# A change to a kernel

A Trainium2 kernel in Tile for eight cores. Each change is traced through the code before it is run; then its result is given, and at the end why.

## The inputs

From the reference program:

~~~python
kernel_name = 'mk_perceiver_d1_seqx_r4_5e67eb'
~~~

The reference program's inputs, by name, type and shape, before any split over the cores:

~~~text
x: bfloat16 [1, 128, 256]
ctx_1024: bfloat16 [1, 12544, 256]
L0_xattn_Wq: bfloat16 [256, 1024]
L0_xattn_Wk: bfloat16 [256, 1024]
L0_xattn_Wv: bfloat16 [256, 1024]
L0_xattn_Wo: bfloat16 [1024, 256]
L0_attn_W_qkv: bfloat16 [768, 256]
L0_attn_proj: bfloat16 [16, 16, 128]
L0_attn_W_out: bfloat16 [256, 256]
L0_attn_b_out: bfloat16 [256]
L0_ffn_gate_w: bfloat16 [16, 256]
L0_ffn_w1: bfloat16 [16, 256, 1024]
L0_ffn_w2: bfloat16 [16, 1024, 256]
~~~

## The kernel

This version passes the check below. Parts that the changes do not touch are left out, as marked.

~~~python
import concourse.bass as bass
from concourse import mybir
BF = mybir.dt.bfloat16
F32 = mybir.dt.float32
ALU = mybir.AluOpType
ACT = mybir.ActivationFunctionType
ENG = mybir.EngineType
MESH = ("core_a", "core_b", "hbm")
GROUPS = [list(range(8))]
NT = 12
E1 = 65
SAFE = (70.0 / 0.125) ** 2
def input_shard_spec():
    return {
        "L0_attn_proj": (MESH, None, None),
        "L0_ffn_w1": (MESH, None, None),
        "L0_ffn_w2": (MESH, None, None),
    }
def kernel(tc, ins, outs):
    nc = tc.nc
    x_d = ins["x"]
    ctx_d = ins["ctx_1024"]
    out_d = outs[0]
    pid = nc.partition_id()
    with tc.sbuf_pool(name="const", bufs=1) as cp, tc.sbuf_pool(name="work", bufs=1) as wp:
        x_sb = cp.tile([128, 256], BF, name="x_sb")
        nc.sync.dma_start(out=x_sb[:], in_=x_d[0])
        nc.scalar.preload_act_table_set("natural_log_exp_and_others")
        ctx_sb = cp.tile([128, NT + 1, 256], BF, name="ctx_sb")
        wq_sb = cp.tile([128, 4, 64], BF, name="wq_sb")
        wko = cp.tile([128, 4, 64], BF, name="wko")
        wk_sb = cp.tile([128, 2, 1024], BF, name="wk_sb")
        wv_sb = cp.tile([128, 2, 1024], BF, name="wv_sb")
        wk_src = ins["L0_xattn_Wk"].rearrange("(c p) n -> p c n", p=128)
        wv_src = ins["L0_xattn_Wv"].rearrange("(c p) n -> p c n", p=128)
        def load_ctx(eng, t, n, row):
            eng.dma_start(out=ctx_sb[:, t:t + n, :],
                          in_=ctx_d[0, bass.ds(row, 128 * n), :].rearrange("(t p) d -> p t d", p=128))
# ... lines 39 to 47 left out
        eps = cp.tile([128, 1], F32, name="eps")
        nc.vector.memset(eps[:], 1e-5)
        lneps = cp.tile([128, 1], F32, name="lneps")
        nc.vector.memset(lneps[:], -18.420680743952367)
        warm = cp.tile([128, 512], BF, name="warm")
        nc.vector.memset(warm[:], 0.0)
        ones = cp.tile([128, 128], BF, name="ones")
        nc.vector.memset(ones[:], 1.0)
        n2 = cp.tile([128, NT + 1], F32, name="n2")
        sc = cp.tile([128, NT + 1], F32, name="sc")
        qn_all = cp.tile([128, 8, 1], F32, name="qn_all")
        fl_all = cp.tile([128, 8, 1], F32, name="fl_all")
        flag = cp.tile([1, 1], mybir.dt.int32, name="flag")
        ident = cp.tile([128, 128], BF, name="ident")
# ... lines 62 to 64 left out
        v_sb = cp.tile([128, NT, 2, 8, E1], BF, name="v_sb")
        nc.vector.memset(v_sb[:, :, :, :, 64:65], 1.0)
        kT = cp.tile([128, 2, 4, NT * 128], BF, name="kT")
        q_x = cp.tile([128, 2, 256], BF, name="q_x")
        wkx = cp.tile([128, 2, 2, 128], BF, name="wkx")
        wvx = cp.tile([128, 2, 2, 128], BF, name="wvx")
        vx_sb = cp.tile([128, 4, E1], BF, name="vx_sb")
        nc.vector.memset(vx_sb[:, :, 64:65], 1.0)
        xfull = cp.tile([128, 2, 8, E1], BF, name="xfull")
        wqk16 = cp.tile([16, 4, 256], BF, name="wqk16")
        wvg = cp.tile([48, 256], BF, name="wvg")
        proj_sb = cp.tile([16, 2, 128], BF, name="proj_sb")
        wout_sb = cp.tile([128, 2, 256], BF, name="wout_sb")
        bout_sb = cp.tile([1, 256], BF, name="bout_sb")
        boutT = cp.tile([128, 2, 1], BF, name="boutT")
        wo_sb = cp.tile([128, 8, 256], BF, name="wo_sb")
        w1_sb = cp.tile([128, 2, 2, 1024], BF, name="w1_sb")
        w2_sb = cp.tile([128, 2, 8, 256], BF, name="w2_sb")
        tri = cp.tile([128, 128], BF, name="tri")
        iota_e = cp.tile([128, 16], mybir.dt.uint32, name="iota_e")
        eoff = cp.tile([1, 16], BF, name="eoff")
        ones_row = cp.tile([1, 128], BF, name="ones_row")
        slot = cp.tile([128, 16, 32], F32, name="slot")
        slotT = cp.tile([64, 8], F32, name="slotT")
        slot_own = cp.tile([128, 2, 10], F32, name="slot_own")
        v1 = cp.tile([128, 2, 17], BF, name="v1")
        eo = cp.tile([64, 256], BF, name="eo")
        eo_all = cp.tile([64, 8, 256], BF, name="eo_all")
        def own_cols(w, i, n):
            return w[:].rearrange("p c (h f) -> p c h f", h=2)[:, :, :, bass.ds(i * n, n)]
        def late_loads(after):
            for w in (wqk16, wk_sb, wv_sb):
# ... lines 97 to 122 left out
        def late_constants():
# ... lines 124 to 126 left out
            nc.gpsimd.iota(iota_e[:], pattern=[[1, 16]], base=0, channel_multiplier=0)
            nc.gpsimd.iota(eoff[:], pattern=[[128, 16]], base=0, channel_multiplier=0, allow_small_or_imprecise_dtypes=True)
            nc.gpsimd.memset(ones_row[:], 1.0)
            nc.gpsimd.memset(slot[:], -1.0)
            nc.gpsimd.iota(slot[:, :, 0:10], pattern=[[128, 16], [1, 10]], base=1, channel_multiplier=0,
                           allow_small_or_imprecise_dtypes=True)
            nc.gpsimd.tensor_copy(out=slot_own[:], in_=slot[:, bass.ds(pid * 2, 2), 0:10])
            nc.gpsimd.memset(eo_all[:], 0.0)
            nc.gpsimd.memset(slotT[:], -1.0)
            for e in range(2):
                nc.gpsimd.iota(slotT[32 * e:32 * e + 10, :], pattern=[[256, 8]], base=128 * e + 1, channel_multiplier=1,
                               allow_small_or_imprecise_dtypes=True)
        def rstd_of(src, name, st=None):
            if st is None:
                st = wp.tile([128, 6], F32, name=name + "_st", tag=name + "_st")
                nc.vector.bn_stats(out=st[:], in_=src)
            mv = wp.tile([128, 2], F32, name=name + "_mv", tag=name + "_mv")
            nc.vector.bn_aggr(out=mv[:], in_=st[:])
            lnv = wp.tile([128, 1], F32, name=name + "_ln", tag=name + "_ln")
            nc.scalar.activation(out=lnv[:], in_=mv[:, 1:2], func=ACT.Ln, bias=eps[:])
            rstd = wp.tile([128, 1], F32, name=name + "_rs", tag=name + "_rs")
            nc.scalar.activation(out=rstd[:], in_=lnv[:], func=ACT.Exp, scale=-0.5)
            return mv, rstd, lnv
        ctxT = cp.tile([128, 2, (NT + 1) * 128], BF, name="ctxT")
        q_all = [cp.tile([128, 8, 128], BF, name=f"q_all{h}") for h in range(2)]
        wall = cp.tile([128, 2, 544], BF, name="wall")
        gateT = cp.tile([128, 2, 16], BF, name="gateT")
        woutT = cp.tile([128, 2, 256], BF, name="woutT")
        wgT = cp.tile([128, 2, 16], BF, name="wgT")
        bg = cp.tile([1, 16], BF, name="bg")
        recv = [wp.tile([128, 8, E1], BF, name=f"recv{h}") for h in range(2)]
        part = [wp.tile([128, 8, E1], BF, name=f"part{h}") for h in range(2)]
        o_sb = wp.tile([128, 2, 64], BF, name="o_sb")
        oT = wp.tile([128, 128], BF, name="oT")
        oT_all = wp.tile([128, 8, 128], BF, name="oT_all")
        def exchange(dst, src, **kw):
            with tc.collective(replica_groups=GROUPS, shared_outs=[dst], sems=1) as cc:
                inc = cc.remote_dma_broadcast_einops(dst, src, remote_sem=cc.sems[0], **kw)
                cc.wait_inc(cc.sems[0], inc, acquire=[dst])
        with tc.psum_pool(name="pa", bufs=1) as pa, tc.manual_schedule(engines={ENG.PE, ENG.DVE, ENG.Activation, ENG.Pool, ENG.SP}):
            with tc.psum_pool(name="ps", bufs=1) as ps:
                def dummy(n):
                    wps = pa.tile([128, 512], F32, name="wps", tag="u", bufs=2)
                    for _ in range(n):
                        nc.tensor.matmul(wps[:], lhsT=warm[:, 0:128], rhs=warm[:], start=True, stop=True)
                def ctx_transpose(t0, n, act=False, tag="u"):
                    ct_ps = pa.tile([128, 2, 512], BF, name="ct_ps", tag=tag, bufs=2 if tag == "u" else 1)
                    for j in range(n):
                        for c in range(2):
                            nc.tensor.transpose(ct_ps[:, c, 128 * j:128 * j + 128], ctx_sb[:, t0 + j, 128 * c:128 * c + 128], ident[:])
                    if act:
                        nc.scalar.copy(out=ctxT[:, :, 128 * t0:128 * (t0 + n)], in_=ct_ps[:, :, 0:128 * n])
                    else:
                        nc.vector.tensor_copy(out=ctxT[:, :, 128 * t0:128 * (t0 + n)], in_=ct_ps[:, :, 0:128 * n])
                def evacuate(dst, src, act):
                    if act:
                        nc.scalar.copy(out=dst, in_=src)
                    else:
                        nc.vector.tensor_copy(out=dst, in_=src)
                def k_cols(i, h):
                    return lambda c: wk_sb[:, c, 512 * h + 128 * i:512 * h + 128 * i + 128]
                def k_pair(i, h, g):
                    k_ps = ps.tile([128, 2, 512], F32, name="kk_ps", tag="S", bufs=2)
                    for j in range(2):
                        for c in range(2):
                            nc.tensor.matmul(k_ps[:, j, :], lhsT=k_cols(i + j, h)(c), rhs=ctxT[:, c, 512 * g:512 * g + 512],
                                             start=c == 0, stop=c == 1)
                    for j in range(2):
                        evacuate(kT[:, h, i + j, 512 * g:512 * g + 512], k_ps[:, j, :], j == 0)
                def k_unit(i, h, g, act):
                    k_ps = pa.tile([128, 512], F32, name="k_ps", tag="u", bufs=2)
                    for c in range(2):
                        nc.tensor.matmul(k_ps[:], lhsT=k_cols(i, h)(c), rhs=ctxT[:, c, 512 * g:512 * g + 512], start=c == 0, stop=c == 1)
                    evacuate(kT[:, h, i, 512 * g:512 * g + 512], k_ps[:], act)
                def v_unit(t, h, act):
                    v_ps = pa.tile([128, 512], F32, name="v_ps", tag="u", bufs=2)
                    for c in range(2):
                        nc.tensor.matmul(v_ps[:], lhsT=ctxT[:, c, 128 * t:128 * t + 128], rhs=wv_sb[:, c, 512 * h:512 * h + 512],
                                         start=c == 0, stop=c == 1)
                    evacuate(v_sb[:, t, h, :, 0:64], v_ps[:].rearrange("p (r d) -> p r d", r=8), act)
                k_units = [(i, h, g) for h in range(2) for g in range(NT // 4) for i in range(4)][4:]
                v_units = [(t, h) for h in range(2) for t in range(NT)]
                def next_k(act=False):
                    if k_units:
                        k_unit(*k_units.pop(0), act)
                def next_v(act=False):
                    if v_units:
                        v_unit(*v_units.pop(0), act)
                def norms(t0, t1):
                    for t in range(t0, t1):
                        nsq = wp.tile([128, 256], BF, name="nsq", tag="nsq", bufs=2)
                        nc.scalar.activation(out=nsq[:], in_=ctx_sb[:, t, :], func=ACT.Square, accum_out=n2[:, t:t + 1])
                ok = wp.tile([128, NT + 1], F32, name="ok")
                qm2 = wp.tile([128, 1], F32, name="qm2")
                def scales(t0, t1):
                    nc.vector.tensor_scalar(out=ok[:, t0:t1], in0=n2[:, t0:t1], scalar1=qm2[:], scalar2=SAFE, op0=ALU.mult, op1=ALU.is_lt)
                    nc.vector.tensor_scalar(out=sc[:, t0:t1], in0=ok[:, t0:t1], scalar1=0.125, scalar2=None, op0=ALU.mult)
                mv, rstd, _ = rstd_of(x_sb[:], "ln1")
                xn = wp.tile([128, 256], BF, name="xn")
                nc.vector.tensor_scalar(out=xn[:], in0=x_sb[:], scalar1=mv[:, 0:1], scalar2=rstd[:], op0=ALU.subtract, op1=ALU.mult)
                dummy(7)
                tp = pa.tile([128, 2, 128], BF, name="tp", tag="acc0")
                for c in range(2):
                    nc.tensor.transpose(tp[:, c, :], xn[:].rearrange("p (k c) -> p c k", c=2)[:, c, :], ident[:])
                xnT = wp.tile([128, 2, 128], BF, name="xnT")
                nc.vector.tensor_copy(out=xnT[:], in_=tp[:])
                dummy(2)
                q_ps = pa.tile([128, 2, 128], F32, name="q_ps", tag="acc0")
# ... lines 235 to 239 left out
                q_own = wp.tile([128, 2, 128], BF, name="q_own")
                nc.vector.tensor_copy(out=q_own[:], in_=q_ps[:])
                norms(0, 2)
                ctx_transpose(0, 2, True)
                wkt_ps = pa.tile([128, 2, 128], BF, name="wkt_ps", tag="acc1")
                for c in range(2):
                    nc.tensor.transpose(wkt_ps[:, c, :], wko[:, 2 * c:2 * c + 2, :].rearrange("p h d -> p (h d)"), ident[:])
                wkT = wp.tile([128, 2, 128], BF, name="wkT")
                nc.vector.tensor_copy(out=wkT[:], in_=wkt_ps[:])
                ctx_transpose(2, 2)
                qt_own = wp.tile([128, 2, 2, 128], BF, name="qt_own")
                sq = wp.tile([128, 2, 2, 128], BF, name="sq")
                qt_ps = [pa.tile([128, 2, 128], F32, name="qt_ps", tag=f"acc{h}") for h in range(2)]
                for h in range(2):
                    for c in range(2):
                        nc.tensor.matmul(qt_ps[h][:, c, :], lhsT=wkT[64 * h:64 * h + 64, c, :],
                                         rhs=q_own[64 * h:64 * h + 64, h, :], start=True, stop=True)
                    nc.scalar.activation(out=sq[:, h], in_=qt_ps[h][:], func=ACT.Square)
                k_pair(0, 0, 0)
                qn_ps = pa.tile([128, 2, 128], F32, name="qn_ps", tag="u", bufs=2)
                for c in range(2):
                    nc.tensor.matmul(qn_ps[:], lhsT=ones[:], rhs=sq[:, :, c, :], start=c == 0, stop=c == 1)
                qn = wp.tile([128, 1], F32, name="qn")
                nc.vector.tensor_reduce(out=qn[:], in_=qn_ps[:].rearrange("p h l -> p (h l)"), axis=mybir.AxisListType.X, op=ALU.max)
                norms(2, 4)
                k_pair(2, 0, 0)
                with tc.collective(replica_groups=GROUPS, shared_outs=[q_all[0][:], q_all[1][:], qn_all[:]], sems=3) as cc:
                    incs = [cc.remote_dma_broadcast_einops(q_all[h][:], q_own[:, h, :], remote_sem=cc.sems[h], repeat="R p f -> S p R f")
                            for h in range(2)]
                    incs.append(cc.remote_dma_broadcast_einops(qn_all[:], qn[:], remote_sem=cc.sems[2], repeat="R p f -> S p R f"))
                    for i, t in enumerate((q_all[0], q_all[1], qn_all)):
                        cc.wait_inc(cc.sems[i], incs[i], acquire=[t[:]])
                late_loads(q_all[1][0:1, 0, 0:1])
                late_constants()
                next_v()
                nc.vector.tensor_reduce(out=qm2[:], in_=qn_all[:].rearrange("p r f -> p (r f)"), axis=mybir.AxisListType.X, op=ALU.max)
                scales(0, 4)
                for h in range(2):
                    nc.vector.tensor_copy(out=qt_own[:, h], in_=qt_ps[h][:])
                wqc = wp.tile([16, 4, 256], BF, name="wqc")
                wvc = wp.tile([48, 256], BF, name="wvc")
                sm = wp.tile([48, 6], F32, name="sm")
                wc = wp.tile([48, 6], F32, name="wc")
                def prep0():
                    nc.vector.tensor_reduce(out=sm[:, 4:5], in_=wvg[:], axis=mybir.AxisListType.X, op=ALU.add)
                    for i in range(4):
                        nc.vector.tensor_reduce(out=sm[0:16, i:i + 1], in_=wqk16[:, i, :], axis=mybir.AxisListType.X, op=ALU.add)
                    nc.vector.tensor_scalar(out=wc[0:16, 0:4], in0=sm[0:16, 0:4], scalar1=1.0 / 256, scalar2=None, op0=ALU.mult)
                    nc.vector.tensor_scalar(out=wc[:, 4:5], in0=sm[:, 4:5], scalar1=1.0 / 256, scalar2=None, op0=ALU.mult)
                    for i in range(4):
                        nc.gpsimd.tensor_scalar(out=wqc[:, i, :], in0=wqk16[:, i, :], scalar1=wc[0:16, i:i + 1], scalar2=None, op0=ALU.subtract)
                    nc.gpsimd.tensor_scalar(out=wvc[:], in0=wvg[:], scalar1=wc[:, 4:5], scalar2=None, op0=ALU.subtract)
                def av(acc, t, h, p_sb):
                    for r in range(8):
                        o = 512 * (r % 2) + 128 * (r // 2)
                        nc.tensor.matmul(acc[r // 4][:, (r % 4) * E1:(r % 4 + 1) * E1], lhsT=p_sb[:, o:o + 128],
                                         rhs=v_sb[:, t, h, r, :], start=(t == 0 and r % 4 == 0), stop=(t == NT - 1),
                                         skip_group_check=True)
                def score(t, h, split=False):
                    p_sb = wp.tile([128, 1024], BF, name="p_sb", tag="p_sb", bufs=5)
                    s_ps = ps.tile([128, 2, 512], F32, name="s_ps", tag="S", bufs=2)
                    banks = [s_ps[:, g, :] for g in range(2)]
                    for r in range(8):
                        i, g = divmod(r, 2)
                        nc.tensor.matmul(banks[g][:, 128 * i:128 * i + 128], lhsT=kT[64 * g:64 * g + 64, h, i, 128 * t:128 * t + 128],
                                         rhs=q_all[h][64 * g:64 * g + 64, r, :], start=True, stop=True, skip_group_check=True)
                    if split:
                        for g in range(2):
                            nc.scalar.activation(out=p_sb[:, 512 * g:512 * g + 512], in_=banks[g], func=ACT.Exp, scale=sc[:, t:t + 1])
                    else:
                        nc.scalar.activation(out=p_sb[:], in_=s_ps[:].rearrange("p a b -> p (a b)"), func=ACT.Exp, scale=sc[:, t:t + 1])
                    return p_sb
                def extra_kv():
                    vx_ps = pa.tile([128, 256], F32, name="vx_ps", tag="u", bufs=2)
                    for c in range(2):
                        nc.tensor.matmul(vx_ps[:], lhsT=ctxT[:, c, 128 * NT:128 * NT + 128], rhs=wvx[:, c].rearrange("p h f -> p (h f)"),
                                         start=c == 0, stop=c == 1)
                    nc.vector.tensor_copy(out=vx_sb[:, :, 0:64], in_=vx_ps[:].rearrange("p (h d) -> p h d", h=4))
                    kx_ps = pa.tile([128, 2, 128], F32, name="kx_ps", tag="u", bufs=2)
                    for h in range(2):
                        for c in range(2):
                            nc.tensor.matmul(kx_ps[:, h, :], lhsT=wkx[:, c, h, :], rhs=ctxT[:, c, 128 * NT:128 * NT + 128], start=c == 0, stop=c == 1)
                    kx = wp.tile([128, 2, 128], BF, name="kx")
                    nc.vector.tensor_copy(out=kx[:], in_=kx_ps[:])
                    return kx
                def extra_scores(kx):
                    sx_ps = pa.tile([128, 2, 2, 128], F32, name="sx_ps", tag="u", bufs=2)
                    for h in range(2):
                        nc.tensor.matmul(sx_ps[:, h], lhsT=kx[:, h, :], rhs=q_x[:, h, :], start=True, stop=True)
                    px = wp.tile([128, 2, 2, 128], BF, name="px")
                    nc.scalar.activation(out=px[:].rearrange("p h r l -> p (h r l)"), in_=sx_ps[:].rearrange("p h r l -> p (h r l)"), func=ACT.Exp,
                                         scale=sc[:, NT:NT + 1])
                    return px
                def extra_av(px):
                    ax_ps = pa.tile([128, 2, 2, E1], F32, name="ax_ps", tag="u", bufs=2)
                    for h in range(2):
                        for r in range(2):
                            nc.tensor.matmul(ax_ps[:, h, r, :], lhsT=px[:, h, r, :], rhs=vx_sb[:, 2 * h + r, :], start=True, stop=True)
                    nc.vector.tensor_copy(out=xfull[:, :, bass.ds(quad * 2, 2), :], in_=ax_ps[:])
                def normalise(h, o):
                    rden = wp.tile([128, 1], F32, name="rden", tag="rden", bufs=2)
                    nc.vector.reciprocal(out=rden[:], in_=o[:, 64:65])
                    nc.vector.tensor_scalar(out=o_sb[:, h, :], in0=o[:, 0:64], scalar1=rden[:], scalar2=None, op0=ALU.mult)
                def merge(h):
                    o_ps = pa.tile([128, E1], F32, name="o_ps", tag="u", bufs=2)
                    for r in range(8):
                        nc.tensor.matmul(o_ps[:], lhsT=ident[:], rhs=recv[h][:, r, :], start=r == 0, stop=r == 7)
                    normalise(h, o_ps[:])
                def safety_flag():
                    okr = wp.tile([128, 1], BF, name="okr")
                    nc.vector.tensor_reduce(out=okr[:], in_=fl_all[:].rearrange("p r f -> p (r f)"), axis=mybir.AxisListType.X, op=ALU.min)
                    fl_ps = pa.tile([1, 1], F32, name="fl_ps", tag="u", bufs=2)
                    nc.tensor.matmul(fl_ps[:], lhsT=okr[:], rhs=ones[:, 0:1], start=True, stop=True)
                    nc.vector.tensor_scalar(out=flag[:], in0=fl_ps[:], scalar1=127.5, scalar2=None, op0=ALU.is_lt)
                def head_out(h):
                    w = slice(64 * h, 64 * h + 64)
                    ot_ps = pa.tile([128, 128], BF, name="ot_ps", tag="u", bufs=2)
                    if h == 0:
                        nc.tensor.transpose(ot_ps[0:64, :], o_sb[:, 0, :], ident[:])
                    else:
                        nc.tensor.transpose(ot_ps[:], o_sb[:].rearrange("p h d -> p (h d)"), ident[:])
                    nc.vector.tensor_copy(out=oT[w, :], in_=ot_ps[w, :])
                    exchange(oT_all[w], oT[w, :], repeat="R p f -> S p R f")
                def flush(h, acc):
                    for b in range(2):
                        dst = part[h][:, 4 * b:4 * b + 4, :]
                        src = acc[b][:].rearrange("p (r e) -> p r e", r=4)
                        if h == 0:
                            nc.vector.tensor_tensor(out=dst, in0=src, in1=xfull[:, 0, 4 * b:4 * b + 4, :], op=ALU.add)
                        elif b == 0:
                            nc.vector.tensor_copy(out=dst, in_=src)
                        else:
                            nc.scalar.copy(out=dst, in_=src)
                    exchange(recv[h][:], part[h][:], rearrange="R p S f -> S p R f")
                accs = [[pa.tile([128, 4 * E1], F32, name=f"acc{b}", tag=f"acc{b}") for b in range(2)], None]
                pend = []
                for i in range(NT):
                    h, t = divmod(2 * i, NT)
                    p_sb = [score(t, h), score(t + 1, h, i == NT - 1)]
                    if i == NT // 2 + 1:
                        accs[1] = [pa.tile([128, 4 * E1], F32, name=f"accb{b}", tag="acc%d" % b) for b in range(2)]
                    if i == NT - 1:
                        for b in range(2):
                            nc.tensor.matmul(accs[1][b][:], lhsT=ident[:], rhs=xfull[:, 1, 4 * b:4 * b + 4, :].rearrange("p r e -> p (r e)"),
                                             start=False, stop=False, skip_group_check=True)
                    if i == 0:
                        ctx_transpose(4, 4, tag="acc0")
                        ctx_transpose(8, 4, tag="acc0")
                        ctx_transpose(12, 1, tag="acc1")
                    units = "k" * (2 if i < 10 else 0) + "v" * (1 if i == NT - 1 else 2)
                    units = {"kkvv": "vkvk"}.get(units, units)
                    n = 0
                    for u in units[:2]:
                        next_k() if u == "k" else next_v()
                        n += 1
                    for a in pend:
                        av(accs[a[1]], *a)
                    if i == NT // 2:
                        flush(0, accs[0])
                    pend = [(t, h, p_sb[0]), (t + 1, h, p_sb[1])]
                    for u in units[2:]:
                        next_k() if u == "k" else next_v()
                    for t0, t1 in {1: [(4, 6)], 2: [(6, 8), (12, 13)], 3: [(8, 10)], 4: [(10, 12)]}.get(i + 1, []):
                        norms(t0, t1)
                    if i == 3:
                        kx = extra_kv()
                    if i == 4:
                        px = extra_scores(kx)
                    if i == 5:
                        extra_av(px)
                    for t0, t1 in {0: [(4, 6)], 1: [(6, 8), (12, 13)], 2: [(8, 10)], 3: [(10, 12)]}.get(i, []):
                        scales(t0, t1)
                    if i == 3:
                        okm = wp.tile([128, 1], F32, name="okm")
                        nc.vector.tensor_reduce(out=okm[:], in_=ok[:], axis=mybir.AxisListType.X, op=ALU.min)
                        exchange(fl_all[:], okm[:], repeat="R p f -> S p R f")
                    if i == 7:
                        prep0()
                    if i == 8:
                        merge(0)
                    if i == 9:
                        head_out(0)
                    if i == 10:
                        safety_flag()
                assert not v_units and not k_units, (v_units, k_units)
                for a in pend:
                    av(accs[1], *a)
                flush(1, accs[1])
            with tc.psum_pool(name="pt", bufs=1) as pt:
                d_ps = pt.tile([128, 512], F32, name="d_ps")
                warming = [True]
                def dummy(n, w=512):
                    for _ in range(n if warming[0] else 0):
                        nc.tensor.matmul(d_ps[:, 0:w], lhsT=warm[:, 0:128], rhs=warm[:, 0:w], start=True, stop=True)
                def project():
                    for r in range(8):
                        y_mm(oT_all[:, r, :], wo_sb[:, r, :], stop=r == 7)
                y_ps = pa.tile([128, 256], F32, name="y_ps", tag="acc1")
                def y_mm(lhsT, rhs, start=False, stop=False):
                    nc.tensor.matmul(y_ps[:], lhsT=lhsT, rhs=rhs, start=start, stop=stop, skip_group_check=True)
                def prep1(s):
                    wf_ps = pt.tile([128, 2, 2, 128], F32, name="wf_ps", tag="kq"[s])
                    for c in range(2):
                        for h in range(2):
                            nc.tensor.matmul(wf_ps[:, c, h, :], lhsT=wqc[:, 2 * s + h, 128 * c:128 * c + 128],
                                             rhs=proj_sb[:, h, :], start=True, stop=True)
                    o = 288 if s == 0 else 0
                    nc.scalar.copy(out=wall[:, :, o:o + 256], in_=wf_ps[:].rearrange("p c h f -> p c (h f)"))
                def prep2():
                    wt_ps = pt.tile([128, 2, 512], BF, name="wt_ps", tag="lg")
                    for c in range(2):
                        nc.tensor.transpose(wt_ps[:, c, 0:48], wvc[:, 128 * c:128 * c + 128], ident[0:48, 0:48])
                        for k in range(2):
                            nc.tensor.transpose(wt_ps[:, c, 128 + 128 * k:256 + 128 * k], wout_sb[:, k, 128 * c:128 * c + 128], ident[:])
                    nc.scalar.copy(out=wall[:, :, 256:288], in_=wt_ps[:, :, 0:32])
                    nc.scalar.copy(out=gateT[:], in_=wt_ps[:, :, 32:48])
                    nc.scalar.copy(out=woutT[:], in_=wt_ps[:, :, 128:384])
                def prep3():
                    wg_ps = pt.tile([128, 3, 16], F32, name="wg_ps", tag="k")
                    for ci in range(2):
                        for co in range(2):
                            nc.tensor.matmul(wg_ps[:, ci, :], lhsT=wout_sb[:, co, 128 * ci:128 * ci + 128], rhs=gateT[:, co, :],
                                             start=co == 0, stop=co == 1)
                    for co in range(2):
                        nc.tensor.matmul(wg_ps[0:1, 2, :], lhsT=boutT[:, co, :], rhs=gateT[:, co, :], start=co == 0, stop=co == 1)
                    nc.scalar.copy(out=wgT[:], in_=wg_ps[:, 0:2, :])
                    nc.scalar.copy(out=bg[:], in_=wg_ps[0:1, 2, :])
                def finish_layers():
                    xb = wp.tile([128, 256], BF, name="xb", tag="xb")
                    nc.vector.tensor_copy(out=xb[:], in_=y_ps[:])
                    t1_ps = pa.tile([128, 2, 128], BF, name="t1_ps", tag="acc0")
# ... lines 471 to 474 left out
                    ez = wp.tile([128, 1], F32, name="ez", tag="ez")
                    nc.scalar.activation(out=ez[:], in_=lnv1[:], func=ACT.Exp, scale=0.5, bias=lneps[:])
                    xbT = wp.tile([128, 2, 128], BF, name="xbT", tag="xbT")
                    nc.vector.tensor_copy(out=xbT[:], in_=t1_ps[:])
                    hb = wp.tile([128, 1], F32, name="hb", tag="hb")
                    nc.vector.tensor_scalar(out=hb[:], in0=lnv1[:], scalar1=0.5, scalar2=None, op0=ALU.mult)
                    q_ps = pt.tile([128, 256], F32, name="q_ps", tag="q")
                    for c in range(2):
                        nc.tensor.matmul(q_ps[:], lhsT=xbT[:, c, :], rhs=wall[:, c, 288:544], start=c == 0, stop=c == 1)
                    k_ps = pt.tile([128, 288], F32, name="k_ps", tag="k")
                    for c in range(2):
                        nc.tensor.matmul(k_ps[:], lhsT=xbT[:, c, :], rhs=wall[:, c, 0:288], start=c == 0, stop=c == 1)
                    lg_ps = pt.tile([128, 16], F32, name="lg_ps", tag="lg")
                    for c in range(2):
                        nc.tensor.matmul(lg_ps[:], lhsT=xbT[:, c, :], rhs=gateT[:, c, :], start=c == 0, stop=False, skip_group_check=True)
                    nc.tensor.matmul(lg_ps[:], lhsT=ones_row[:], rhs=bg[:], start=False, stop=False, skip_group_check=True)
                    y_mm(ones_row[:], bout_sb[:])
                    dummy(8, 256)
                    km = wp.tile([128, 256], F32, name="km", tag="km")
                    qm = wp.tile([128, 256], F32, name="qm", tag="qm")
                    ke = wp.tile([128, 256], F32, name="ke", tag="ke")
                    qe = wp.tile([128, 256], F32, name="qe", tag="qe")
                    kp = wp.tile([128, 256], BF, name="kp", tag="kp")
                    qp = wp.tile([128, 256], BF, name="qp", tag="qp")
                    nc.vector.tensor_scalar(out=qm[:], in0=q_ps[:], scalar1=0.0, scalar2=None, op0=ALU.min)
                    nc.vector.tensor_scalar(out=km[:], in0=k_ps[:, 0:256], scalar1=0.0, scalar2=None, op0=ALU.min)
                    nc.scalar.activation(out=qe[:], in_=qm[:], func=ACT.Exp, scale=rs1[:], bias=hb[:])
                    nc.scalar.activation(out=ke[:], in_=km[:], func=ACT.Exp, scale=rs1[:], bias=hb[:])
                    nc.vector.tensor_scalar(out=v1[:, :, 0:16], in0=k_ps[:, 256:288].rearrange("p (h d) -> p h d", h=2), scalar1=rs1[:],
                                            scalar2=rs1[:], op0=ALU.mult, op1=ALU.mult)
                    nc.vector.scalar_tensor_tensor(out=qp[:], in0=q_ps[:], scalar=0.0, in1=qe[:], op0=ALU.max, op1=ALU.add)
                    nc.vector.scalar_tensor_tensor(out=kp[:], in0=k_ps[:, 0:256], scalar=0.0, in1=ke[:], op0=ALU.max, op1=ALU.add)
                    nc.gpsimd.tensor_copy(out=v1[:, :, 16:17], in_=rs1[:].unsqueeze(1).to_broadcast([128, 2, 1]))
                    qpt_ps = pa.tile([128, 2, 128], BF, name="qpt_ps", tag="u", bufs=2)
                    for h in range(2):
                        nc.tensor.transpose(qpt_ps[:, h, :], qp[:, 128 * h:128 * h + 128], ident[:])
                    kv_ps = pa.tile([128, 2, 17], F32, name="kv_ps", tag="acc0")
                    for h in range(2):
                        nc.tensor.matmul(kv_ps[:, h, :], lhsT=kp[:, 128 * h:128 * h + 128], rhs=v1[:, h, :], start=True, stop=True)
                    dummy(1, 256)
                    qpT = wp.tile([128, 2, 128], BF, name="qpT", tag="qpT")
                    nc.vector.tensor_copy(out=qpT[:], in_=qpt_ps[:])
                    kv = wp.tile([128, 2, 17], BF, name="kv", tag="kv")
                    nc.scalar.copy(out=kv[:], in_=kv_ps[:])
                    a_ps = pa.tile([128, 2, 17], F32, name="a_ps", tag="u", bufs=2)
                    for h in range(2):
                        nc.tensor.matmul(a_ps[:, h, :], lhsT=qpT[:, h, :], rhs=kv[:, h, :], start=True, stop=True)
                    dummy(12, 256)
                    z = wp.tile([128, 2], F32, name="z", tag="z")
                    nc.vector.tensor_scalar(out=z[:], in0=a_ps[:, :, 16], scalar1=ez[:], scalar2=None, op0=ALU.add)
                    rz = wp.tile([128, 2], F32, name="rz", tag="rz")
                    nc.vector.reciprocal(out=rz[:], in_=z[:])
                    a_sb = wp.tile([128, 2, 16], BF, name="a_sb", tag="a_sb")
                    nc.vector.tensor_tensor(out=a_sb[:], in0=a_ps[:, :, 0:16], in1=rz[:].unsqueeze(2).to_broadcast([128, 2, 16]), op=ALU.mult)
                    a_all = wp.tile([128, 8, 32], BF, name="a_all", tag="a_all")
                    exchange(a_all[:], a_sb[:].rearrange("p h d -> p (h d)"), repeat="R p f -> S p R f")
                    at_ps = pa.tile([128, 2, 128], BF, name="at_ps", tag="acc0")
# ... lines 532 to 534 left out
                    aT = wp.tile([128, 2, 128], BF, name="aT", tag="aT")
                    nc.vector.tensor_copy(out=aT[:], in_=at_ps[:])
                    for c in range(2):
                        nc.tensor.matmul(lg_ps[:], lhsT=aT[:, c, :], rhs=wgT[:, c, :], start=False, stop=c == 1, skip_group_check=True)
                    for c in range(2):
                        y_mm(aT[:, c, :], woutT[:, c, :], stop=c == 1)
                    mx8 = wp.tile([128, 8], F32, name="mx8", tag="mx8")
                    ix8 = wp.tile([128, 8], mybir.dt.uint32, name="ix8", tag="ix8")
                    nc.vector.max(out=mx8[:], in_=lg_ps[:])
                    nc.vector.max_index(out=ix8[:], in_max=mx8[:], in_values=lg_ps[:])
                    lg = wp.tile([128, 16], F32, name="lg", tag="lg")
                    nc.scalar.copy(out=lg[:], in_=lg_ps[:])
                    st3 = wp.tile([128, 6], F32, name="st3", tag="st3")
                    nc.vector.bn_stats(out=st3[:], in_=y_ps[:])
                    mask = wp.tile([128, 16], BF, name="mask", tag="mask")
                    nc.vector.tensor_tensor(out=mask[:], in0=iota_e[:], in1=ix8[:, 0:1].to_broadcast([128, 16]), op=ALU.is_equal)
                    mv3, rs3, _ = rstd_of(None, "ln3", st3)
                    rk_ps = pa.tile([128, 16], F32, name="rk_ps", tag="u", bufs=2)
                    nc.tensor.matmul(rk_ps[:], lhsT=ones_row[:], rhs=eoff[:], start=True, stop=False)
                    dummy(1, 256)
                    nc.tensor.matmul(rk_ps[:], lhsT=tri[:], rhs=mask[:], start=False, stop=True)
                    dummy(8, 256)
                    x2c = wp.tile([128, 256], BF, name="x2c", tag="x2c")
                    nc.vector.tensor_scalar(out=x2c[:], in0=y_ps[:], scalar1=mv3[:, 0:1], scalar2=None, op0=ALU.subtract)
                    pos = wp.tile([128, 1], F32, name="pos", tag="pos")
                    scr = wp.tile([128, 16], F32, name="scr", tag="scr")
                    nc.vector.scalar_tensor_tensor(out=scr[:], in0=rk_ps[:], scalar=1.0, in1=mask[:], op0=ALU.mult, op1=ALU.mult, accum_out=pos[:])
                    d_own = wp.tile([128, 20], BF, name="d_own", tag="d_own")
                    nc.vector.tensor_scalar(out=d_own[:], in0=slot_own[:].rearrange("p e c -> p (e c)"), scalar1=pos[:], scalar2=rs3[:],
                                            op0=ALU.is_equal, op1=ALU.mult)
                    dp_ps = pa.tile([128, 2, 20], F32, name="dp_ps", tag="acc0")
                    for c in range(2):
                        nc.tensor.matmul(dp_ps[:, c, :], lhsT=x2c[:, 128 * c:128 * c + 128], rhs=d_own[:], start=True, stop=True)
                    dummy(2, 256)
                    dp = wp.tile([128, 2, 20], BF, name="dp", tag="dp")
                    nc.vector.tensor_copy(out=dp[:], in_=dp_ps[:])
                    hT = wp.tile([128, 2, 8, 10], BF, name="hT", tag="hT")
                    for e in range(2):
                        h_ps = pt.tile([128, 8, 10], F32, name="h_ps", tag="kq"[e])
                        for f in range(8):
                            for c in range(2):
                                nc.tensor.matmul(h_ps[:, f, :], lhsT=w1_sb[:, e, c, 128 * f:128 * f + 128],
                                                 rhs=dp[:, c, 10 * e:10 * e + 10], start=c == 0, stop=c == 1)
                        nc.scalar.activation(out=hT[:, e], in_=h_ps[:], func=ACT.Gelu_apprx_tanh)
                    pe128 = wp.tile([128, 1], F32, name="pe128", tag="pe128")
                    nc.vector.tensor_scalar(out=pe128[:], in0=ix8[:, 0:1], scalar1=128.0, scalar2=None, op0=ALU.mult)
                    prk = wp.tile([128, 1], F32, name="prk", tag="prk")
                    nc.vector.tensor_tensor(out=prk[:], in0=pos[:], in1=pe128[:], op=ALU.subtract)
                    pdiag = wp.tile([128, 2, 128], BF, name="pdiag", tag="pdiag")
                    nc.vector.tensor_scalar(out=pdiag[:, 0, :], in0=ident[:], scalar1=pe128[:], scalar2=None, op0=ALU.mult)
                    nc.vector.tensor_scalar(out=pdiag[:, 1, :], in0=ident[:], scalar1=prk[:], scalar2=None, op0=ALU.mult)
                    pt_ps = pt.tile([64, 128], F32, name="pt_ps", tag="lg")
                    for i in range(2):
                        nc.tensor.matmul(pt_ps[:], lhsT=ones[:, 0:64], rhs=pdiag[:, i, :], start=i == 0, stop=i == 1)
                    eo_ps = [pa.tile([128, 256], F32, name="eo_ps", tag="u", bufs=2) for e in range(2)]
# ... lines 590 to 593 left out
                    nmx = wp.tile([128, 1], F32, name="nmx", tag="nmx")
                    nc.vector.tensor_scalar(out=nmx[:], in0=mx8[:, 0:1], scalar1=rs3[:], scalar2=-1.0, op0=ALU.mult, op1=ALU.mult)
                    le = wp.tile([128, 16], F32, name="le", tag="le")
                    lsum = wp.tile([128, 1], F32, name="lsum", tag="lsum")
                    x2 = wp.tile([128, 256], F32, name="x2", tag="x2")
                    nc.vector.tensor_copy(out=x2[:], in_=y_ps[:])
                    dT = wp.tile([64, 8, 128], BF, name="dT", tag="dT")
# ... lines 601 to 603 left out
                    nc.scalar.copy(out=eo[32:42, :], in_=eo_ps[1][32:42, :])
                    nc.scalar.activation(out=le[:], in_=lg[:], func=ACT.Exp, bias=nmx[:], scale=rs3[:], accum_out=lsum[:])
                    wgt = wp.tile([128, 1], F32, name="wgt", tag="wgt")
                    nc.vector.reciprocal(out=wgt[:], in_=lsum[:])
# ... lines 608 to 613 left out
                    f_ps = pt.tile([128, 256], F32, name="f_ps", tag="k")
                    for r in range(8):
                        nc.tensor.matmul(f_ps[:], lhsT=dT[:, r, :], rhs=eo_all[:, r, :], start=r == 0, stop=r == 7)
                    o_fin = wp.tile([128, 256], BF, name="o_fin", tag="o_fin")
                    nc.vector.scalar_tensor_tensor(out=o_fin[:], in0=f_ps[:], scalar=wgt[:], in1=x2[:], op0=ALU.mult, op1=ALU.add)
                    nc.sync.dma_start(out=out_d[0], in_=o_fin[:])
                dummy(11, 256)
                merge(1)
                y_mm(ident[:], x_sb[:], start=True)
                prep2()
                head_out(1)
                prep1(0)
                prep1(1)
# ... lines 627 to 629 left out
                project()
                dummy(5, 256)
                finish_layers()
                unsafe = nc.values_load(flag[:], min_val=0, max_val=1)
                with tc.If(unsafe > 0):
                    warming[0] = False
                    wvo = wp.tile([128, 2, 128], BF, name="wvo")
                    nc.gpsimd.tensor_copy(out=wvo[:].rearrange("p c (h d) -> p c h d", h=2), in_=own_cols(wv_sb, pid, 64))
                    rmax = wp.tile([128, 2], F32, name="rmax")
                    nc.vector.memset(rmax[:], -1e30)
                    oacc = wp.tile([128, 2, E1], F32, name="oacc")
                    nc.vector.memset(oacc[:], 0.0)
                    with tc.For_i(0, 98, 1) as it:
                        cx = wp.tile([128, 256], BF, name="cx")
                        nc.sync.dma_start(out=cx[:], in_=ctx_d[0, bass.ds(it * 128, 128), :])
                        cxt_ps = pa.tile([128, 2, 2, 128], BF, name="cxt_ps", tag="acc0")
                        for c in range(2):
                            nc.tensor.transpose(cxt_ps[:, 0, c, :], cx[:, 128 * c:128 * c + 128], ident[:])
                            nc.tensor.transpose(cxt_ps[:, 1, c, :], cx[:].rearrange("p (k c) -> p c k", c=2)[:, c, :], ident[:])
                        cxT = wp.tile([128, 2, 2, 128], BF, name="cxT")
                        nc.vector.tensor_copy(out=cxT[:], in_=cxt_ps[:])
                        ve_ps = pt.tile([128, 128], F32, name="ve_ps", tag="k")
                        for c in range(2):
                            nc.tensor.matmul(ve_ps[:], lhsT=cxT[:, 0, c, :], rhs=wvo[:, c, :], start=c == 0, stop=c == 1)
                        ve = wp.tile([128, 2, E1], BF, name="ve")
                        nc.vector.memset(ve[:, :, 64:65], 1.0)
                        nc.vector.tensor_copy(out=ve[:, :, 0:64], in_=ve_ps[:].rearrange("p (h d) -> p h d", h=2))
                        for h in range(2):
                            se_ps = pt.tile([128, 128], F32, name="se_ps", tag="q")
                            for c in range(2):
                                nc.tensor.matmul(se_ps[:], lhsT=qt_own[:, h, c, :], rhs=cxT[:, 1, c, :], start=c == 0, stop=c == 1)
                            tm = wp.tile([128, 1], F32, name="tm", tag="tm")
                            nc.vector.tensor_reduce(out=tm[:], in_=se_ps[:], axis=mybir.AxisListType.X, op=ALU.max)
                            nm = wp.tile([128, 1], F32, name="nm", tag="nm")
                            nc.vector.tensor_scalar(out=nm[:], in0=tm[:], scalar1=0.125, scalar2=rmax[:, h:h + 1], op0=ALU.mult, op1=ALU.max)
                            nc.vector.tensor_scalar(out=nm[:], in0=nm[:], scalar1=-1.0, scalar2=None, op0=ALU.mult)
                            fix = wp.tile([128, 1], F32, name="fix", tag="fix")
                            nc.scalar.activation(out=fix[:], in_=rmax[:, h:h + 1], func=ACT.Exp, bias=nm[:])
                            nc.vector.tensor_scalar(out=rmax[:, h:h + 1], in0=nm[:], scalar1=-1.0, scalar2=None, op0=ALU.mult)
                            pe = wp.tile([128, 128], BF, name="pe", tag="pe")
                            nc.scalar.activation(out=pe[:], in_=se_ps[:], func=ACT.Exp, scale=0.125, bias=nm[:])
                            pet_ps = pa.tile([128, 128], BF, name="pet_ps", tag="u", bufs=2)
                            nc.tensor.transpose(pet_ps[:], pe[:], ident[:])
                            peT = wp.tile([128, 128], BF, name="peT", tag="peT")
                            nc.vector.tensor_copy(out=peT[:], in_=pet_ps[:])
                            oe_ps = pa.tile([128, E1], F32, name="oe_ps", tag="u", bufs=2)
                            nc.tensor.matmul(oe_ps[:], lhsT=peT[:], rhs=ve[:, h, :], start=True, stop=True)
                            nc.vector.scalar_tensor_tensor(out=oacc[:, h, :], in0=oacc[:, h, :], scalar=fix[:], in1=oe_ps[:], op0=ALU.mult, op1=ALU.add)
                    for h in range(2):
                        normalise(h, oacc[:, h, :])
                        head_out(h)
                    y_mm(ident[:], x_sb[:], start=True)
                    project()
                    finish_layers()
~~~

## The check

Each version is built for the chip and then run in the instruction-level simulator with its race detector on. The run must end, and the outputs must be finite and agree with the reference within bounds. A version can fail by a data race, a semaphore race, a deadlock, NaN or inf, wrong values, a read of memory that it has not written, or a refusal by the build. The simulator fills memory that was never written with NaN and refuses most reads of bytes that still belong to an earlier tile. Tile gives a tile its slot at its first write; tiles of one tag take their slots in the order in which the code first writes them, while other ready work may be reordered; a deadlock over slots is found when the kernel is built.

## Change 1, to the kernel above

~~~diff
--- before.py
+++ after.py
@@ -185,16 +185,8 @@
                         nc.vector.tensor_copy(out=dst, in_=src)
                 def k_cols(i, h):
                     return lambda c: wk_sb[:, c, 512 * h + 128 * i:512 * h + 128 * i + 128]
-                def k_pair(i, h, g):
-                    k_ps = ps.tile([128, 2, 512], F32, name="kk_ps", tag="S", bufs=2)
-                    for j in range(2):
-                        for c in range(2):
-                            nc.tensor.matmul(k_ps[:, j, :], lhsT=k_cols(i + j, h)(c), rhs=ctxT[:, c, 512 * g:512 * g + 512],
-                                             start=c == 0, stop=c == 1)
-                    for j in range(2):
-                        evacuate(kT[:, h, i + j, 512 * g:512 * g + 512], k_ps[:, j, :], j == 0)
-                def k_unit(i, h, g, act):
-                    k_ps = pa.tile([128, 512], F32, name="k_ps", tag="u", bufs=2)
+                def k_unit(i, h, g, act, pool=pa, tag="u"):
+                    k_ps = pool.tile([128, 512], F32, name="k_ps", tag=tag, bufs=2)
                     for c in range(2):
                         nc.tensor.matmul(k_ps[:], lhsT=k_cols(i, h)(c), rhs=ctxT[:, c, 512 * g:512 * g + 512], start=c == 0, stop=c == 1)
                     evacuate(kT[:, h, i, 512 * g:512 * g + 512], k_ps[:], act)
@@ -247,22 +239,26 @@
                 wkT = wp.tile([128, 2, 128], BF, name="wkT")
                 nc.vector.tensor_copy(out=wkT[:], in_=wkt_ps[:])
                 ctx_transpose(2, 2)
-                qt_own = wp.tile([128, 2, 2, 128], BF, name="qt_own")
+                def folded_query(h, **kw):
+                    qt_ps = pa.tile([128, 2, 128], F32, name="qt_ps", **kw)
+                    for c in range(2):
+                        nc.tensor.matmul(qt_ps[:, c, :], lhsT=wkT[64 * h:64 * h + 64, c, :],
+                                         rhs=q_own[64 * h:64 * h + 64, h, :], start=True, stop=True)
+                    return qt_ps
                 sq = wp.tile([128, 2, 2, 128], BF, name="sq")
-                qt_ps = [pa.tile([128, 2, 128], F32, name="qt_ps", tag=f"acc{h}") for h in range(2)]
                 for h in range(2):
-                    for c in range(2):
-                        nc.tensor.matmul(qt_ps[h][:, c, :], lhsT=wkT[64 * h:64 * h + 64, c, :],
-                                         rhs=q_own[64 * h:64 * h + 64, h, :], start=True, stop=True)
-                    nc.scalar.activation(out=sq[:, h], in_=qt_ps[h][:], func=ACT.Square)
-                k_pair(0, 0, 0)
-                qn_ps = pa.tile([128, 2, 128], F32, name="qn_ps", tag="u", bufs=2)
+                    qt_ps = folded_query(h, tag=f"acc{h}")
+                    nc.scalar.activation(out=sq[:, h], in_=qt_ps[:], func=ACT.Square)
+                k_unit(0, 0, 0, True)
+                k_unit(1, 0, 0, False)
+                qn_ps = pa.tile([128, 2, 128], F32, name="qn_ps", tag="acc0")
                 for c in range(2):
                     nc.tensor.matmul(qn_ps[:], lhsT=ones[:], rhs=sq[:, :, c, :], start=c == 0, stop=c == 1)
                 qn = wp.tile([128, 1], F32, name="qn")
                 nc.vector.tensor_reduce(out=qn[:], in_=qn_ps[:].rearrange("p h l -> p (h l)"), axis=mybir.AxisListType.X, op=ALU.max)
+                k_unit(2, 0, 0, True, ps, "S")
+                k_unit(3, 0, 0, False, ps, "S")
                 norms(2, 4)
-                k_pair(2, 0, 0)
                 with tc.collective(replica_groups=GROUPS, shared_outs=[q_all[0][:], q_all[1][:], qn_all[:]], sems=3) as cc:
                     incs = [cc.remote_dma_broadcast_einops(q_all[h][:], q_own[:, h, :], remote_sem=cc.sems[h], repeat="R p f -> S p R f")
                             for h in range(2)]
@@ -274,8 +270,6 @@
                 next_v()
                 nc.vector.tensor_reduce(out=qm2[:], in_=qn_all[:].rearrange("p r f -> p (r f)"), axis=mybir.AxisListType.X, op=ALU.max)
                 scales(0, 4)
-                for h in range(2):
-                    nc.vector.tensor_copy(out=qt_own[:, h], in_=qt_ps[h][:])
                 wqc = wp.tile([16, 4, 256], BF, name="wqc")
                 wvc = wp.tile([48, 256], BF, name="wvc")
                 sm = wp.tile([48, 6], F32, name="sm")
@@ -384,9 +378,22 @@
                                              start=False, stop=False, skip_group_check=True)
                     if i == 0:
                         ctx_transpose(4, 4, tag="acc0")
-                        ctx_transpose(8, 4, tag="acc0")
-                        ctx_transpose(12, 1, tag="acc1")
+                        ctx_transpose(8, 4, tag="acc1")
+                    if i == 1:
+                        ctx_transpose(12, 1)
                     units = "k" * (2 if i < 10 else 0) + "v" * (1 if i == NT - 1 else 2)
+                    if i == 9:
+                        merge(0)
+                    if i == 10:
+                        head_out(0)
+                    if i == 11:
+                        safety_flag()
+                    if i == 3:
+                        kx = extra_kv()
+                    if i == 4:
+                        px = extra_scores(kx)
+                    if i == 5:
+                        extra_av(px)
                     units = {"kkvv": "vkvk"}.get(units, units)
                     n = 0
                     for u in units[:2]:
@@ -401,12 +408,6 @@
                         next_k() if u == "k" else next_v()
                     for t0, t1 in {1: [(4, 6)], 2: [(6, 8), (12, 13)], 3: [(8, 10)], 4: [(10, 12)]}.get(i + 1, []):
                         norms(t0, t1)
-                    if i == 3:
-                        kx = extra_kv()
-                    if i == 4:
-                        px = extra_scores(kx)
-                    if i == 5:
-                        extra_av(px)
                     for t0, t1 in {0: [(4, 6)], 1: [(6, 8), (12, 13)], 2: [(8, 10)], 3: [(10, 12)]}.get(i, []):
                         scales(t0, t1)
                     if i == 3:
@@ -415,12 +416,6 @@
                         exchange(fl_all[:], okm[:], repeat="R p f -> S p R f")
                     if i == 7:
                         prep0()
-                    if i == 8:
-                        merge(0)
-                    if i == 9:
-                        head_out(0)
-                    if i == 10:
-                        safety_flag()
                 assert not v_units and not k_units, (v_units, k_units)
                 for a in pend:
                     av(accs[1], *a)
@@ -635,6 +630,9 @@
                     warming[0] = False
                     wvo = wp.tile([128, 2, 128], BF, name="wvo")
                     nc.gpsimd.tensor_copy(out=wvo[:].rearrange("p c (h d) -> p c h d", h=2), in_=own_cols(wv_sb, pid, 64))
+                    qt_own = wp.tile([128, 2, 2, 128], BF, name="qt_own")
+                    for h in range(2):
+                        nc.vector.tensor_copy(out=qt_own[:, h], in_=folded_query(h, tag="u", bufs=2)[:])
                     rmax = wp.tile([128, 2], F32, name="rmax")
                     nc.vector.memset(rmax[:], -1e30)
                     oacc = wp.tile([128, 2, E1], F32, name="oacc")
~~~

### Trace

1. Hunks in order.
 - (a) `k_pair` goes; `k_unit` gains `pool=pa, tag="u"`. This touches PSUM tags `u` and `S`.
 - (b) `folded_query` replaces the list `qt_ps`; tags `acc0`/`acc1`. The four first key units become `k_unit` calls, two in `u` and two in `ps`/`S`. `qn_ps` moves from `u` to `acc0`. `norms(2, 4)` moves behind the fourth unit.
 - (c) The early copies into `qt_own` go.
 - (d) `ctx_transpose(8, 4)` moves to `acc1`; `ctx_transpose(12, 1)` moves to trip 1 and tag `u`. `merge(0)`, `head_out(0)` and `safety_flag` move to the fronts of trips 9, 10, 11; the `extra_*` calls move to the fronts of trips 3, 4, 5.
 - (e) The later removals are the other halves of those moves.
 - (f) In the `If`, `qt_own` is allocated and filled from `folded_query(h, tag="u", bufs=2)`.

2. PSUM space. `pa` has `u` with 2 slots of one bank ([128,512] F32 = 2048 bytes; `ct_ps` [128,2,512] BF = 2048), plus `acc0` and `acc1`: 4 banks. `ps` has `S` with 2 slots of [128,2,512] F32 = 4096 bytes: 4 banks. The total is 8, equal to the limit. The new `k_ps` in `S` is [128,512], half a slot; a tag's slots are sized to its largest tile, so its being the first tile written there does not shrink the slot. The total stays at 8.

3. Does every first key unit still get written? The list is sliced with `[4:]`, dropping (0..3, h=0, g=0). The new calls are `k_unit(0, 0, 0, True)`, `(1, 0, 0, False)`, `(2, 0, 0, True, ps, "S")`, `(3, 0, 0, False, ps, "S")`: the same four. They read `ctxT[:, c, 0:512]`, written by `ctx_transpose(0, 2, True)` (0:256) and `ctx_transpose(2, 2)` (256:512). `next_k` passes `act` fourth, so the defaults apply. Each output is 512 fp32, one bank. Coverage is complete.

4. Can the prologue's slots block under the fixed order?
 - PE: qt h=0, qt h=1, k0, k1, qn, k2, k3.
 - ACT: Square 0, Square 1, copy k0, copy k2, norms 2 and 3.
 - DVE: ctxT copy, copy k1, qn reduce, copy k3.
 - Tag `u`: k0 and k1 take the slots of the two `ct_ps` tiles, emptied by an ACT copy and a DVE copy earlier in those queues.
 - `acc0`: tp, q_ps, qt h=0, qn. The qn write waits for Square 0 to release the bank, and its operand `sq` already demands both Squares. Both precede every ACT copy that depends on later PE work.
 - `S`: k2 and k3 take fresh slots; `score(0, 0)` and `score(1, 0)` wait for their evacuations, queued earlier.
 All edges point backward in code order, so no cycle forms.

5. Does `qn_ps` in `acc0` destroy a value still wanted? The old code read `qt_ps` late, in `nc.vector.tensor_copy(out=qt_own[:, h], in_=qt_ps[h][:])`; that read is gone. The only remaining reader of the early tile is `nc.scalar.activation(out=sq[:, h], in_=qt_ps[:], func=ACT.Square)`. Nothing later reads the overwritten bytes.

6. Accumulation state. `qn_ps` opens with `start=c == 0`, which by the Trainium skill's PSUM page clears the bits of the whole bank in the written quadrants; no other group is open in `acc0`. The two c columns of `folded_query` each have `start=True, stop=True` on disjoint columns, and a cleared bit leaves data in place. h=0 uses array rows 0-63 and h=1 rows 64-127. The skill warns of row tiles sharing a bank; here they sit in `acc0` and `acc1`, and in the `If` in two `u` tiles live in different slots. Within one h both matmuls use the same row tile.

7. Loop, trip 0. `accs[0]` is created before the loop but first written in trip 1, so the slot order is set by writes. `acc0`: qn, ct(4..7), accs[0][0]. `acc1`: wkt, qt h=1, ct(8..11), accs[0][1]. Both `ct_ps` tiles are drained by DVE copies before trip 1's `av` in code order. ctxT 512:1536 is ready. Units "vkvk": v(1,0), k(0,0,1), v(2,0), k(1,0,1); g=1 reads columns 512:1024. Good.

8. Trip 1. `ctx_transpose(12, 1)` takes a `u` slot, writes [128, 2, 0:128] and copies exactly that range to ctxT 1536:1664. Then come v(3), k(2,0,1), then `av` for t=0,1, which needs v 0 and 1. Trip 2 scores t=4,5, with all four g=1 units written. `norms(12, 13)` is issued at trip 1 (key i+1 = 2), followed by `scales(12, 13)` at the same trip.

9. Do the moved `extra_*` calls read early? `extra_kv` at trip 3 reads ctxT 1536:1664 from trip 1. `extra_scores` at trip 4 uses `kx` from trip 3 and `sc[:, 12]` from trip 1. `extra_av` at trip 5 uses `px`; `xfull[:, 0]` is first used by `flush(0)` at trip 6. The loads of `wkx`, `wvx`, `q_x` and the definition of `quad` are in lines left out; the printed calls remain after `late_loads`. Their `u` tiles are read on DVE or ACT directly after the PE writes, so the pair keeps turning.

10. Trip 9 `merge(0)`: `recv[0]` comes from trip 6's `exchange`, whose `wait_inc` acquires it. PE waits there on peers whose flush depends on trip 6 only, so no core waits on another's trip 9. `o_ps` is read by `normalise`, writing `o_sb[:, 0]`. Trip 10 transposes `o_sb[:, 0, :]`, after its write. Trip 11's `safety_flag` reads `fl_all` from trip 3's exchange; `flag` is loaded only after `finish_layers`. Collective order stays q, flags, flush 0, head 0, flush 1, head 1, identical on all cores.

11. Last trips: k units 20 = 2 x 10; v units 1 + 2 x 11 + 1 = 24, so the assertion holds. `accs[1]` is created at trip 7, after flush 0 at trip 6. Trip 11 adds `xfull[:, 1]` into open groups; `safety_flag` uses a `u` bank, outside them.

12. The `If`. Does anything overwrite `wkT` or `q_own` first? Both are `wp` tiles under their own names, written once; the broadcast only reads `q_own`. `folded_query` matmuls have bf16 operands in SBUF, F32 PSUM output, and a DVE copy [128,2,128] into `qt_own[:, h]`. `qt_own` is allocated before `For_i`, and both halves are written before its read. The preceding `u` tiles (`eo_ps` and earlier) were all consumed in `finish_layers`. Two extra `u` tiles before the loop, each immediately read, leave the loop's four per trip unaffected. `qt_own` keeps its 1 KiB per partition.

13. Forecast. No fault is met. The riskiest new access is `qn_ps` in the bank of the h=0 folded query; it closes by the `Square` into `sq`, which is both the bank's last reader and the operand of the qn matmul. Residual doubt lies in the one-bank tile opening tag `S` and the new PSUM tiles inside the `If`. A pass is expected.

Verdict before the run: it passes the check (chance of passing: 88 in 100).

### Result

The version passed the check.

## Why change 1 passed

A near version deadlocked:

~~~text
concourse.bass_interp.DeadlockException: Deadlock detected!
Tile qt_ps_1473 (needed by I-1474, InstMatmult from kernel.py::245) is waiting for a slot of tag 'acc1' of pool 'pa' (bufs=1); all of that tag's slots are held by y_ps_1115.
If the tiles on a line above must be live at the same time, raise bufs= for their tag or give some of them another tag.
Core 0, ins I-1475, InstMatmult from kernel.py::245 deadlocked waiting for instruction I-1474, InstMatmult from kernel.py::245 to start in instruction I-1475
Core 0, ins I-1476, InstTensorCopy from kernel.py::635 deadlocked waiting for instruction I-1474, InstMatmult from kernel.py::245 to complete in instruction I-1476
[cut]
~~~

From that version to this one:

~~~diff
--- before.py
+++ after.py
@@ -240,6 +240,6 @@
                 nc.vector.tensor_copy(out=wkT[:], in_=wkt_ps[:])
                 ctx_transpose(2, 2)
-                def folded_query(h):
-                    qt_ps = pa.tile([128, 2, 128], F32, name="qt_ps", tag=f"acc{h}")
+                def folded_query(h, **kw):
+                    qt_ps = pa.tile([128, 2, 128], F32, name="qt_ps", **kw)
                     for c in range(2):
                         nc.tensor.matmul(qt_ps[:, c, :], lhsT=wkT[64 * h:64 * h + 64, c, :],
@@ -248,5 +248,5 @@
                 sq = wp.tile([128, 2, 2, 128], BF, name="sq")
                 for h in range(2):
-                    qt_ps = folded_query(h)
+                    qt_ps = folded_query(h, tag=f"acc{h}")
                     nc.scalar.activation(out=sq[:, h], in_=qt_ps[:], func=ACT.Square)
                 k_unit(0, 0, 0, True)
@@ -633,5 +633,5 @@
                     qt_own = wp.tile([128, 2, 2, 128], BF, name="qt_own")
                     for h in range(2):
-                        nc.vector.tensor_copy(out=qt_own[:, h], in_=folded_query(h)[:])
+                        nc.vector.tensor_copy(out=qt_own[:, h], in_=folded_query(h, tag="u", bufs=2)[:])
                     rmax = wp.tile([128, 2], F32, name="rmax")
                     nc.vector.memset(rmax[:], -1e30)
~~~

The change delays the `qt_own` copies until the `If`, so the folded query is computed a second time there and needs PSUM slots late in the kernel. This is where it could most easily break.

`y_ps` is allocated once with `tag="acc1"`, before the `If`. Inside the arm it is written again by `y_mm(ident[:], x_sb[:], start=True)` and `project()`, and read by `finish_layers()`. Its single slot is therefore still held when `folded_query` runs, and those uses come after the loop that needs `qt_own`.

The near version hard-coded `tag=f"acc{h}"`, so h=1 asked for `acc1`. The message names this: `qt_ps_1473` waits for `acc1`, "held by y_ps_1115". I-1474 could not start, and the copy I-1476 waited on it. That the build finds slot deadlocks is given with the check; that a live tile keeps its slot comes from the message.

The passing line is `folded_query(h, tag="u", bufs=2)`. The last `u` tiles written before the arm, the two `eo_ps`, belong to the finished first `finish_layers()`, and each new tile is read at once by its copy. The early calls may keep `acc0`/`acc1` because `y_ps` is first written only after the attention loop. The original kernel was protected by copying `qt_ps` into `qt_own` before the loop.

On a chip. No chip run of this version is shown, and a pass in the simulator leaves that open.

The trace in hindsight. The forecast was right. Step 12 decided it: it checked that earlier `u` tiles were consumed and that the two new ones are read immediately. It never noted that `y_ps` occupies `acc1` across the `If`, so it did not say why `u` was needed. Step 13 instead ranked `qn_ps` in `acc0` as riskiest; that access is sound, but it is not where the near version broke. The result settles the doubt in step 13 about the one-bank tile opening tag `S` and the building of the new PSUM tiles in the `If`. Whether the checked inputs execute that arm is not shown. Step 9 rests on left-out loads and on `quad`; step 12 rests partly on the left-out reader of `eo_ps[0]`.

To carry over. When a helper that allocates a PSUM tile is called again later, in a conditional arm, list which tile holds each of its tags' slots at that point and whether that tile is still used after the call; a one-slot tag that was free in the prologue may be held there by a long-lived accumulator.
